# A change to a kernel

A Trainium2 kernel in raw Bass. Each change is traced through the code before it is run; then its result is given, and at the end why.

## The inputs

From the reference program:

~~~python
kernel_name = 'mk_gnn_ffn_d1_gnn_r8_d2da37'
~~~

The reference program's inputs, by name, type and shape:

~~~text
x: float32 [6250, 256]
src: int32 [200000]
dst: int32 [200000]
L0_gnn_W1: float32 [256, 256]
L0_gnn_b1: float32 [256]
L0_gnn_W2: float32 [256, 256]
L0_gnn_b2: float32 [256]
L0_gnn_W3: float32 [256, 256]
L0_gnn_b3: float32 [256]
L0_ffn_attention_mask: float32 [8, 1, 1, 512]
L0_ffn_wr: float32 [256, 1]
L0_ffn_br: float32 [1]
L0_ffn_w1: float32 [256, 1024]
L0_ffn_b1: float32 [1024]
L0_ffn_w2: float32 [1024, 256]
L0_ffn_b2: float32 [256]
~~~

## The kernel

This version passes the check below. Parts that the changes do not touch are left out, as marked.

~~~python
from contextlib import ExitStack
import math
import numpy as np
import concourse.bass as bass
from concourse import mybir
ALU = mybir.AluOpType
ACT = mybir.ActivationFunctionType
AX = mybir.AxisListType
F32 = mybir.dt.float32
F16 = mybir.dt.float16
I32 = mybir.dt.int32
RED = bass.bass_isa.ReduceOp
# ... lines 13 to 25 left out
DENSE = (32, 32, 34)
TD, GATHERED = max(DENSE), min(DENSE)
TWICE = TD - GATHERED
# ... lines 29 to 37 left out
WIDTH_OF = [min((4, 3), key=lambda w: steps_of(t, w) * (400 + TILES * w)) for t in range(TD)]
BASE = [P * t + i for t in range(TD) for i in range(0, P, WIDTH_OF[t])]
WIDTH = [min(WIDTH_OF[t], P - i) for t in range(TD) for i in range(0, P, WIDTH_OF[t])]
QUOTA = [quota(P * t + i, WIDTH_OF[t]) for t in range(TD) for i in range(0, P, WIDTH_OF[t])]
DWIN = len(BASE)
SPARSE0 = DWIN + 1
BASE += [TD * P] + [P * (GATHERED + i) for i in range(TS)]
# ... lines 45 to 54 left out
SBASE = CHD * P
FIRST = [sum(QUOTA[:w]) if w < SPARSE0 else SBASE + sum(QUOTA[SPARSE0:w]) for w in range(WNS + 1)]
SFIRST = [sum(QUOTA[SPARSE0:SPARSE0 + i]) for i in range(TS + 1)]
WINDOW_OF = {FIRST[w] + i: w for w in range(WN) for i in range(QUOTA[w])}
TILE_WINDOW = [BASE.index(P * t) for t in range(TD)] + [DWIN]
DENSE_SETS = sorted(set(DENSE))
IDLE_WINDOWS = [(TILE_WINDOW[d] if d < TD else DWIN, SPARSE0 + d - GATHERED) for d in DENSE_SETS]
# ... lines 62 to 68 left out
BASE_RUNS = runs_of(0, TD, lambda t: WIDTH_OF[t + 1] == WIDTH_OF[t])
# ... lines 70 to 76 left out
TILE_SPANS = [(c, t) for c in range(CHD) for t in range(TD)
# ... lines 78 to 84 left out
def groups_of():
    out = []
    for t in range(TD):
# ... lines 88 to 93 left out
NPAIR = -(-DSTEPS // 2)
RING = 8
EVACS = len(EGROUPS)
PER_TILE = EVACS // TD
ASLOTS = 3
GR = 16
# ... lines 100 to 117 left out
SPARSE_TO = [n * TILES - 30 for n in DENSE]
# ... lines 119 to 121 left out
def merged(layer):
    dense = [(t, i) for t in range(DENSE[layer]) for i in range(TILES)]
    sparse = []
    for t in range(DENSE[layer], TILES):
        sparse += [(t, i) for i in range(1 + steps_gathered(t))] + [None] * PAUSE[layer]
    sparse, n, out = sparse[:-PAUSE[layer]], 0, []
    for d, u in enumerate(dense):
        out.append(u)
        while n < len(sparse) and (d + 1 - SPARSE_FROM[layer]) * len(sparse) >= (n + 1) * (SPARSE_TO[layer] - SPARSE_FROM[layer]):
# ... lines 131 to 134 left out
ORDERS = [sorted(range(TILES), key=lambda t: max(n for n, u in enumerate(s) if u[0] == t)) for s in SEQUENCES]
Q = ORDERS[0] + ORDERS[1] + ORDERS[2]
UNIT = [(l * TILES + ORDERS[l].index(t), i) for l, s in enumerate(SEQUENCES) for t, i in s]
UNITS = len(UNIT)
START = [min(u for u, (p, i) in enumerate(UNIT) if p == q) for q in range(len(Q))]
END = [max(u for u, (p, i) in enumerate(UNIT) if p == q) + 1 for q in range(len(Q))]
SPILL_AT = [END[0], START[TILES] + 150, START[2 * TILES] + 150]
OVER_AT = [SPILL_AT[0] + 45, SPILL_AT[1] + 50, SPILL_AT[2] + 50]
def sum_units():
    out = []
    for q in range(len(Q)):
        u = max(END[q], OVER_AT[q // TILES] + 14)
# ... lines 147 to 153 left out
LATE_TILES = sorted(Q[2 * TILES + k] for k in range(EARLY, TILES))
# ... lines 155 to 180 left out
IS_DENSE = [Q[q] < DENSE[q // TILES] for q in range(len(Q))]
DENSE_Q = [q for q in range(len(Q)) if IS_DENSE[q]]
SPARSE_Q = [q for q in range(len(Q)) if not IS_DENSE[q]]
DENSE_NO = {q: d for d, q in enumerate(DENSE_Q)}
SPARSE_STEP = {q: sum(steps_gathered(Q[p]) for p in SPARSE_Q if p < q) for q in SPARSE_Q}
TILE_PAIR = [FIRST[TILE_WINDOW[n]] // 2 for n in range(TD)] + [NPAIR]
SKEW = 3
EASE = 24
def units_until(n):
    x = n if n <= EASE or not TWICE else EASE + (n - EASE) * (DENSE[0] - 1 - EASE) / (DENSE[0] - EASE)
    x = min(x, DENSE[0] - 1 + (0.3 if n > DENSE[0] else 0))
    t = int(x)
    whole = END[DENSE_Q[t - 1]] if t else 0
    return whole + int((x - t) * (END[DENSE_Q[t]] - whole))
def due_units():
    due = []
    ends = [units_until(n) for n in range(TD)]
    for j in range(NPAIR):
        total = 0
        for n in range(1, TD):
            a, b = TILE_PAIR[n] + SKEW, TILE_PAIR[n + 1] + SKEW
            done = min(max(j + 1 - a, 0), b - a) / (b - a)
            total += int(done * (ends[n] - ends[n - 1]))
        due.append(total)
    return due
DUE = due_units()
SCAN = TILE_PAIR[1]
AHEAD_OF_STEPS, BEFORE = 2, 4
PRODUCT_AT = [t - BEFORE if t < BEFORE else 1 + 2 * (t - BEFORE) for t in range(TILES)]
STATS_BEFORE = 20
EARLY_ROWS = 6
REST_AT, STEPS_FROM, STEPS_AT = 6, 8, 25
NEXT_AT, WORST_AT, ROUNDS_AT = 28, 31, 34
BOUND_AT = (38, 42, 46, 50)
SPILL_FIRST_AT = 82
DIGITS_AT = max(BATCH_AT[-1] + 6, 70)
GE_AT = [DIGITS_AT + 2 + 2 * r for r in range(W + 1)]
SPARSE_DEG_END = DIGITS_AT + 2 + (TS - TWICE + 1) // 2
COUNTED_AT = max(SPARSE_DEG_END, GE_AT[-1] + 2)
COUNTS_AT = COUNTED_AT + 4
SPOTS_OF_AT = COUNTS_AT + 2
DEGREES_AT = SPOTS_OF_AT + 12
DINV_AT = DEGREES_AT + 4
assert BATCH_AT[-1] < SPILL_FIRST_AT < DEGREES_AT
LOW_AT = DINV_AT + 3
SETTLED_OF = [max(b + 1 for b, cs in enumerate(BATCHES) if cs[0] < CHD and cs[0] <= min(2 * j + 1, DSTEPS - 1) // P) if j < SCAN else 0
              for j in range(NPAIR)]
MEASURE_AT = PROD_AT[TILES - 1] + 1
# ... lines 229 to 235 stand in the diff
        out.setdefault(u, []).append(i)
    return out
SUMS = by_unit(SUM_AT)
LOWS = by_unit(PROD_AT[:2 * TILES])
STEP_UNIT = [u for u, (q, i) in enumerate(UNIT) if not IS_DENSE[q] and i]
STEP_TILE = [SFIRST[Q[q] - GATHERED] + i - 1 for q, i in UNIT if not IS_DENSE[q] and i]
STEP_LAYER = [q // TILES for q, i in UNIT if not IS_DENSE[q] and i]
LAYER_STEP = [STEP_LAYER.index(l) for l in range(3)] + [len(STEP_LAYER)]
SPOT_GROUPS = [(g, min(g + 4, LAYER_STEP[l + 1])) for l in range(3) for g in range(LAYER_STEP[l], LAYER_STEP[l + 1], 4)]
SPOT_GROUP_OF = {g: n for n, (a, b) in enumerate(SPOT_GROUPS) for g in range(a, b)}
assert all(STEP_TILE[g] == STEP_TILE[a] + g - a for a, b in SPOT_GROUPS for g in range(a, b))
SPOTS = by_unit([STEP_UNIT[a] - 60 for a, b in SPOT_GROUPS])
NORM_SPACE = 6
XN_FROM = [0] * (len(NORMS) - 1) + [NORMS[-2]]
NORM_TILE = [(g, i) for g, n in enumerate(NORMS) for i in range(n)]
NORM_TILE_AT = [NORM_AT[g] + NORM_SPACE * (i + 1) if g < len(NORMS) - 1 else NORM_AT[g] for g, i in NORM_TILE]
NORM_TILES_OF = by_unit(NORM_TILE_AT)
ROOTED_OF = by_unit([u + 4 if g < len(NORMS) - 1 else u for g, u in enumerate(NORM_AT)])
PAIR_OUT_AT = [u + 70 for u in NORM_AT]
NORMS_OF = by_unit(NORM_AT)
COUNTS_OF = by_unit(COUNT_AT)
ROWS_TURNS = by_unit(ROWS_TURN_AT)
def bank_table():
    banks, before, last, d = [], [], {}, 0
    for q in sorted(range(len(Q)), key=START.__getitem__):
        if not IS_DENSE[q]:
            b = 2
        elif q < TILES:
            b = 2 if Q[q] == 2 else (Q[q] + (Q[q] > 2)) % 2
        else:
            b, d = (3, 4, 5, 0, 1)[d % 5], d + 1
        banks.append((q, b))
        before.append((q, last.get(b, -1)))
        last[b] = q
    return dict(banks), dict(before)
BANK, BANK_BEFORE = bank_table()
SLOT_OF = (3,) + tuple((TD - 4 + m) % ASLOTS for m in range(1, 4))
FREED_BY = {SLOT_OF[m % 4]: max(q for q in DENSE_Q if DENSE_NO[q] - DENSE[0] == m)
            for m in range(len(FETCHED) - 4, len(FETCHED))}
HOT_FREED_BY, W1_FREED_BY, W2_FREED_BY = FREED_BY[2], FREED_BY[0], FREED_BY[3]
assert END[FREED_BY[1]] == UNITS
W1_AT, W2_AT = END[W1_FREED_BY] + 2, END[W2_FREED_BY] + 2
def turn_places():
    hidden = {(0, 3 + i): [s] for i, s in enumerate(BLOCKS[1])} | {(SECOND, 2 + i): [s] for i, s in enumerate(BLOCKS[SECOND + 1])}
    out = {}
    for c in range(2, len(BLOCKS)):
        if c not in (SECOND, SECOND + 1):
            for i, s in enumerate(BLOCKS[c]):
                out.setdefault(BLOCKS[c - 2][min(i, len(BLOCKS[c - 2]) - 1)], []).append(s)
    for i, s in enumerate(BLOCKS[SECOND]):
        out.setdefault(BLOCKS[SECOND - 1][min(i + 1, len(BLOCKS[SECOND - 1]) - 1)], []).append(s)
    return hidden, out
TURN_IN_HIDDEN, TURN_IN_OUT = turn_places()
def choice_ticks():
    at, ticks = 0.0, []
    for c in range(SECOND):
        n = sum(P for s in BLOCKS[c])
        for m in range(HM):
            at += 2 * 4 * n / 2400
            ticks.append((at, "hidden", (c, m)))
        for s in BLOCKS[c - 1] if c else ():
            at += HM * 4 * D / 2400
            ticks.append((at, "out", s))
    return ticks
CHOICE_BEGINS, CHOICE_SPACE = 17.0, 4.0
def choice_places():
    hidden, out, due = {}, {}, CHOICE_BEGINS
    left = list(range(COUNTS_OF_CHOICE + 2))
    for at, kind, place in choice_ticks():
        if left and at >= due:
            k = left.pop(0)
            (hidden if kind == "hidden" else out).setdefault(place, []).append(k)
            due += CHOICE_SPACE if k < COUNTS_OF_CHOICE else 12.0
    assert not left
    return hidden, out
CHOICE_IN_HIDDEN, CHOICE_IN_OUT = choice_places()
STORED_BEFORE = 7
TURNS = by_unit(TURN_AT[:2 * TILES])
EXTRAS = by_unit(EXTRA_AT)
PAIRS_OUT = by_unit(PAIR_OUT_AT)
# ... lines 316 to 323 stand in the diff
CONSTANTS = FIRSTS + 2
LATER_CONSTANTS = 5
ALL_CONSTANTS = CONSTANTS + LATER_CONSTANTS + 8
def build(nc, x, x_turned, dst_rows, dst_over, dst_last, edges, gw, gb, wr, br, w1, b1, w2, b2, out):
    ctx = ExitStack()
    with ctx:
        def sb(name, shape, dt=F32):
            return ctx.enter_context(nc.sbuf_tensor(name, shape, dt))
        pair_dram = nc.dram_tensor("pair_dram", (NP, 2 * D), F32, kind="Internal").ap()
        space = {"a": sb("space_a", [P, TILES * D]), "b": sb("space_b", [P, TILES * D]),
                 "ring": sb("space_ring", [P, ASLOTS * TILES * P // 2]),
                 "tables": sb("space_tables", [P, max(SBASE + SBASE // 2 + RING * (WC + P),
                                               TILES * P // 2 + (KC + 3) * D)]),
                 "rows": sb("space_rows", [P, GR * D]), "work": sb("space_work", [P, 6 * D])}
        ones = sb("ones", [P, P])
        route = sb("route", [P, TILES])
        small, smalli = sb("small", [P, 24]), sb("smalli", [P, 8], I32)
        b1_sb, br_b = sb("b1_sb", [P, HM]), sb("br_b", [P, 1])
        gathered_in = [ctx.enter_context(nc.semaphore(f"gathered_in{i}")) for i in range(SLOTS)]
        graph(nc, ctx, space, gathered_in, ones, route, small, smalli, b1_sb, br_b, x, x_turned, dst_rows, dst_over, dst_last, edges, gw, gb,
              wr, br, w1, b1, w2, b2, pair_dram, out)
def graph(nc, ctx, space, gathered_in, ones, route, small, smalli, b1_sb, br_b, x, x_turned, dst_rows, dst_over, dst_last, edges, gw, gb, wr, br, w1, b1, w2, b2, pair_dram, out):
    def sb(name, shape, dt=F32):
        return ctx.enter_context(nc.sbuf_tensor(name, shape, dt))
    def sem(name):
        return ctx.enter_context(nc.semaphore(name))
    def dram(name, shape, dt=F32):
        return nc.dram_tensor(name, shape, dt, kind="Internal").ap()
    area_a, area_b, area_r, area_t, area_g, area_w = (space[n][:] for n in ("a", "b", "ring", "tables", "rows", "work"))
    adj = dram("adj", (TD, P, TILES * P), F16)
    tab_dram = dram("tab_dram", (WNS, 2 + len(DENSE_SETS)))
    deg_dram = dram("deg_dram", (NP, 1))
    extra = [dram(f"extra{l}", (NP, D)) for l in range(3)]
    row_dram = [dram(f"row_dram{l}", (NP, 2 * D), F16) for l in range(3)]
    over = area_a[:, 0:ET + 1]
    last = area_a[:, ET + 1:ET + 1 + ETILES]
    at = ET + 1 + ETILES
    lesser = [area_t[:, ET + i * ETILES:ET + (i + 1) * ETILES] for i in range(2)]
    which_row = area_a[:, at:at + WNS]
    const_rows = area_a[0:1, at + WNS:at + 3 * WNS].rearrange("p (i w) -> p i w", i=2)
# ... lines 364 to 380 left out
    slots = [area_g[:, i * D:i * D + D].bitcast(F16) for i in range(GR)]
# ... lines 382 to 396 left out
    key = area_t[:, 0:SBASE // 2].bitcast(F16)
# ... lines 398 to 420 left out
    ident, ident16, ones16 = sb("ident", [P, P]), sb("ident16", [P, P], F16), sb("ones16", [P, P], F16)
# ... lines 422 to 464 left out
    xt = [area_b[:, at + c * HALVES * BLOCK * P:at + (c + 1) * HALVES * BLOCK * P].rearrange("p (k n) -> p k n", k=HALVES)
          for c in range(len(BLOCKS))]
    at += len(BLOCKS) * HALVES * BLOCK * P
    spaces = [(area_b, 0, s) for s in BLOCKS[0]]
    spaces += [(area_a, 0, s - len(BLOCKS[0])) for s in range(len(BLOCKS[0]), FIRST_SLOTS)]
    late_a = (TILES * D - (FIRST_SLOTS - BLOCK) * 2 * D - HM * BLOCK * P) // (2 * D)
    spaces += [(area_a, (FIRST_SLOTS - BLOCK) * 2 * D + HM * BLOCK * P, i) for i in range(late_a)]
    spaces += [(area_b, at, i) for i in range(SLOTS - FIRST_SLOTS - late_a)]
    assert at + (SLOTS - FIRST_SLOTS - late_a) * 2 * D <= TILES * D
    rows = [area[:, a + i * 2 * D:a + (i + 1) * 2 * D] for area, a, i in spaces]
    out_sum = area_w[:, 0:2 * D].rearrange("p (i d) -> p i d", i=2)
    product = area_w[:, 2 * D:3 * D]
    tri, tile16, token, bits = sb("tri", [P, P]), sb("tile16", [P, TILES], F16), sb("token", [P, TILES], I32), sb("bits", [P, 15])
    trial_masks = sb("trial_masks", [P, len(ROUNDS), 16], I32)
    list_i, gate, chosen = sb("list_i", [P, SLOTS], I32), sb("gate", [P, SLOTS]), sb("chosen", [P, TILES])
    def choice_views(area, at, n):
        def take(words):
            nonlocal at
            at += words
            return area[:, at - words:at]
        view = {name: take(TILES) for name in ("score", "real", "where")}
        view |= {name: take(2 * TILES) for name in ("zeros", "picked", "column", "ahead", "place")}
        view |= {name: take(TILES).bitcast(I32) for name in ("where_i", "slot_c")}
        view |= {name: take((TILES + 1) // 2).bitcast(F16)[:, 0:TILES] for name in ("slot_c16", "slot_q16")}
        view |= {name: take(16)[:, 0:15] for name in ("tried", "part", "passing")}
        view["kept"] = take(1)
        view |= {name: take(1).bitcast(I32) for name in ("bound", "flip")}
        view["flags"] = take(15 * TILES).rearrange("p (k t) -> p k t", k=15)
        view["own"] = take((TILES * n + 1) // 2).bitcast(F16)[:, 0:TILES * n].rearrange("p (t c) -> p t c", t=TILES)
        view["owned"] = take(TILES * n).bitcast(F16).rearrange("p (t i c) -> p t i c", t=TILES, i=2)
        return view
    choices = [choice_views(area_b, (len(BLOCKS[0]) * 2 + HALVES * BLOCK // 2) * D, CHOICE_SLOTS[0]), choice_views(area_g, 0, CHOICE_SLOTS[1])]
    (c_init, c_pool, c_dve, last_in, over_in, first_in, weights_in, later_in) = (sem(n) for n in (
        "c_init", "c_pool", "c_dve", "last_in", "over_in", "first_weights_in", "weights_in", "later_in"))
    (p_const, p_steps, p_order, p_sum, p_next, p_worst, tab_out, signed) = (sem(n) for n in (
        "p_constants", "p_steps", "p_order", "p_colsum", "p_next", "p_worst", "table_out", "signs_summed"))
    row_in = gathered_in[CH:SLOTS] + [sem(f"row_in{k}") for k in range(WCOLS - SLOTS + CH)]
    pair_in = gathered_in[0:CH]
    x_in = [sem(f"x_in{i}") for i in range(2)]
    xt_in = [sem(f"x_turned_in{g}") for g in range(GROUPS)]
# ... lines 505 to 511 stand in the diff
    old_in, more_rows_in = sem("old_in"), sem("more_rows_in")
    (more_step, more_in, more_ready, more_sum, more_out, overflowed, passed) = (sem(n) for n in (
        "more_step", "more_in", "more_hot", "more_sum", "more_out", "overflowed", "passed"))
    (agg_d, spot, g_used, part_sum, summed, turned_s, relued, product_s, hi_s, lo_s) = (sem(n) for n in (
        "dense_sum", "spot", "gathered_used", "part_sum", "summed", "tile_turned", "relued", "product", "high", "low"))
    a_stored = [sem(f"a_stored{i}") for i in range(ASLOTS)]
    a_in = [sem(f"a_in{i}") for i in range(ASLOTS + 1)]
    g_in = [sem(f"g_in{i}") for i in range(GR)]
    e_in = [sem(f"e_in{i}") for i in range(2)]
    e_scaled = sem("extra_scaled")
    rows_out = [sem(f"rows_out{l}") for l in range(3)]
    xa_in = [sem(f"xa_in{i}") for i in range(2)]
    (m_v, m_p, stat_s, root_s, norm_s, pairs_out, pairs_late, pairs_clear, x_added) = (sem(n) for n in (
        "m_max", "m_all", "stat_step", "root", "xn_ready", "pairs_stored", "late_pairs_stored", "late_pairs_cleared", "x_added"))
    w1_in, w2_in, s_c, s_part, s_count, s_m = (sem(n) for n in (
        "w1_in", "w2_in", "choice_constants", "partial_count", "count_ready", "ties_ready"))
    h_mm, h_act, y_mm, y_out, o_dma, y_t = (sem(n) for n in (
        "hidden_sum", "hidden_ready", "y_ready", "out_ready", "out_stored", "y_read"))
    s_hot, s_list, x_t, x_s = (sem(n) for n in ("slots_hot", "list_ready", "rows_turned", "rows_settled"))
    def ps(name, shape):
        return ctx.enter_context(nc.psum_tensor(name, shape, F32))
    pw = [ps(f"pw{i}", [P, 2, 512]) for i in range(2)]
    ag = [ps(f"ag{i}", [P, 512]) for i in range(3)]
    both = ps("both", [P, 2 * D])
    px = both[:, 0:D]
    ph = [both[:, D:2 * D], pw[1][:, 1, 0:D]]
    spilled = [both[:], pw[1][:, 1, :], pw[1][:, 1, :]]
    consts_1, consts_2 = pw[0][:, 0, 0:WCOLS], pw[0][:, 1, 0:WCOLS]
    next_consts = pw[1][:, 0, 0:2 * WCOLS].rearrange("p (i k) -> p i k", i=2)
    nexts, worst_row = ag[1][:, 64:64 + WCOLS], ag[1][:, 128:256]
    disorder, bound_sum = pw[1][:, 1, 0:1], ag[1][:, 0:D]
    colsum = ag[2][:, 0:D]
    of_steps = [ag[i][:, 0:3 * n].rearrange("p (c i) -> p c i", i=3) for i, n in enumerate((FIRST_CHUNKS, CH - FIRST_CHUNKS))]
    step_counts = ag[1][:, 0:CHD * (W + 1)]
    sparse_degrees = ag[1][0:16, 160:160 + TS * 8]
    degrees = ag[1][:, 300:300 + TILES]
    extra_degrees = ag[0][:, 400:401]
    first_bank = [both[:, 0:D], ag[2][:, 0:D]]
    choice_count, choice_ties = both[:, 0:15], both[:, 64:64 + 4 * TILES]
    listed = [both[:, 320:320 + 2 * n] for n in CHOICE_SLOTS]
# ... lines 552 to 567 left out
    with nc.Block() as block:
        @block.vector
        def _(dve):
# ... lines 571 to 687 left out
            def from_row(r):
                noted(dve.tensor_scalar(ge[:, r, :], key, float(r * TILES), None, ALU.is_ge), f"from {r}")
# ... lines 690 to 731 left out
            def bounds(stage):
# ... lines 733 to 737 left out
                elif stage < 3:
# ... lines 739 to 743 left out
            def one_hots(j):
# ... lines 745 to 751 left out
                dve.tensor_tensor(ohi[:, r, 0:n], iota_two[:, 0:n], key[:, 2 * j:2 * j + 2].unsqueeze(1).broadcast_to([P, n, 2]),
# ... lines 753 to 824 left out
            def norm_tile(k):
# ... lines 826 to 828 left out
                elif i == 0 and g and not XN_FROM[g]:
# ... lines 830 to 874 left out
            def spread(ph):
# ... lines 876 to 892 left out
                done(dve.tensor_tensor(v["own"], iota16[:, 0:n_slots].unsqueeze(1).broadcast_to([P, TILES, n_slots]),
                                       slot_c16.unsqueeze(2).broadcast_to([P, TILES, n_slots]), ALU.is_equal))
                dve.tensor_tensor(v["owned"][:, :, 0], v["own"], tile16[:].unsqueeze(2).broadcast_to([P, TILES, n_slots]), ALU.mult)
                dve.tensor_scalar(v["owned"][:, :, 1], v["own"], part_f[:], None, ALU.mult)
# ... lines 897 to 929 left out
            def choice_part(k):
                if k < COUNTS_OF_CHOICE:
                    after_count(1, k)
                elif k == COUNTS_OF_CHOICE:
# ... lines 934 to 975 left out
            for j in range(SCAN):
# ... lines 977 to 981 left out
                if j in BATCH_AT and j:
                    unpack(BATCH_AT.index(j))
# ... lines 984 to 987 left out
                if j in BOUND_AT:
                    bounds(BOUND_AT.index(j))
# ... lines 990 to 992 left out
                if j in GE_AT:
                    from_row(GE_AT.index(j))
# ... lines 995 to 1018 left out
            while j < NPAIR:
                one_hots(j)
                if j >= LAG:
                    upto(DUE[j - LAG])
# ... lines 1023 to 1037 left out
                if c == SECOND:
                    hidden_turns(c)
        @block.tensor
        def _(pe):
            def turn_batch(b):
                n = len(BATCHES[b])
                pe.wait_ge(c_dve, steps[f"unpacked {b}"])
                if b:
                    pe.wait_ge(settled, b)
                for i in range(n):
                    pe.transpose(ag[0][:, i * P:i * P + P], key_f[b % 2][:, i], ident[:])
                    mm = pe.transpose(ag[0][:, 2 * P + i * P:3 * P + i * P], slo_f[b % 2][:, i], ident[:])
                mm.then_inc(batch_t, 1)
            def product_first(t):
                pe.wait_ge(xt_in[t // KC], 16)
                if t >= 2:
                    pe.wait_ge(l_h, t - 1)
                for f in range(HALVES):
                    mm = pe.matmul(first_bank[t % 2], nodes[:, t, f * P:(f + 1) * P], gw_sb[:, 0, f, :], start=f == 0,
                                   stop=f == HALVES - 1)
                mm.then_inc(l_mm, 1)
            def step(s):
                w, j, i = WINDOW_OF[s], s // 2, s % 2
                v = GROUP_OF[w]
                t, a, b = EGROUPS[v]
                if s == FIRST[a] and v >= 2:
                    pe.wait_ge(evac, v - 1)
                if i == 0:
                    pe.wait_ge(hot, j + 1)
                half, at_c = (w - a) // PER_BANK[WIDTH_OF[t]], (w - a) % PER_BANK[WIDTH_OF[t]] * WIDTH_OF[t] * TILES
                n = WIDTH[w] * TILES
                pe.matmul(pw[v % 2][:, half, at_c:at_c + n], olo[:, j % RING // 2, :, j % 2 * 2 + i], ohi[:, j % RING, 0:n, i],
                          start=s == FIRST[w], stop=s == FIRST[w] + QUOTA[w] - 1, skip_group_check=True).then_inc(used, 1)
            def pair(j):
                for s in range(2 * j, min(2 * j + 2, DSTEPS)):
                    step(s)
            def unit(u):
                q, i = UNIT[u]
                l, t = q // TILES, Q[q]
                if i == 0 and BANK_BEFORE[q] >= 0:
# ... lines 1078 to 1087 stand in the diff
                    a = tiles16[t % ASLOTS if l == 0 else SLOT_OF[(DENSE_NO[q] - DENSE[0]) % 4]]
                    first_of_layer = q % TILES == 0
                    k = ORDERS[l - 1][i] if l and first_of_layer else i
                    if first_of_layer:
                        if l == 0:
# ... lines 1093 to 1099 stand in the diff
                    if i == TILES - 1:
                        mm.then_inc(agg_d, 1)
                else:
                    n = steps_gathered(t)
                    if i == 0:
                        pe.matmul(bank(q), ident16[:], hh[l][:, t, :], start=True, stop=False)
                    else:
                        g = SPARSE_STEP[q] + i - 1
                        pe.wait_ge(g_in[g % GR], 16 * (g // GR + 1))
                        pe.wait_ge(spot, SPOT_GROUP_OF[g] + 1)
                        hot_at = SPOT_GROUP_OF[g] % (HOTS // 4)
                        pe.matmul(bank(q), hots_area[:, hot_at, :, g - SPOT_GROUPS[SPOT_GROUP_OF[g]][0]], slots[g % GR], start=False, stop=i == n).then_inc(g_used, 1)
            def turn_tile(q):
                pe.wait_ge(summed, q + 1)
                pe.wait_ge(lo_s, min(q, TILES))
                if q > TILES:
                    pe.wait_ge(relued, q)
                for f in range(HALVES):
                    mm = pe.transpose(px[:, f * P:(f + 1) * P], u_sb[:, q % 2, f * P:(f + 1) * P], ident[:])
                mm.then_inc(turned_s, 1)
            def product(q):
                l = q // TILES + 1
                pe.wait_ge(relued, q + 1)
                pe.wait_ge(lo_s, q)
                for f in range(HALVES):
                    mm = pe.matmul(ph[l - 1], fresh[:, q % 2, f, :], gw_sb[:, l, f, :], start=f == 0, stop=f == HALVES - 1)
                mm.then_inc(product_s, 1)
            again, inner, n = (pe.alloc_register(r) for r in ("rounds_left", "windows_left", "windows_summed"))
            def spill(l):
                with pe.Fori(0, again):
                    with pe.Fori(0, inner):
                        pe.reg_add(n, n, 1)
                        pe.wait_ge(more_ready, pe.snap(n))
                        pe.sem_inc(passed, 1)
                        if l < 0:
                            mm = pe.matmul(extra_degrees, spot_of(l), ones16[:, 0:1], start=True, stop=True,
                                           skip_group_check=True)
                        else:
                            mm = pe.matmul(spilled[l], spot_of(l), rows_of(l), start=True, stop=True, skip_group_check=True)
                        mm.then_inc(more_sum, 1)
# ... lines 1140 to 1157 left out
            def choice_part(k):
                if k < COUNTS_OF_CHOICE:
                    count_choice(1, k)
                elif k == COUNTS_OF_CHOICE:
# ... lines 1162 to 1164 left out
            def turn(s):
# ... lines 1166 to 1169 left out
                elif s:
# ... lines 1171 to 1202 left out
            def units(limit):
                while at["u"] < limit:
# ... lines 1205 to 1214 left out
                    if at["u"] in SPILL_AT:
                        l = SPILL_AT.index(at["u"])
# ... lines 1217 to 1221 left out
                    while at["turn"] < 2 * TILES and TURN_AT[at["turn"]] <= at["u"]:
                        turn_tile(at["turn"])
                        at["turn"] += 1
                    while at["product"] < 2 * TILES and PROD_AT[at["product"]] <= at["u"]:
# ... lines 1226 to 1273 left out
            for j in range(SCAN):
# ... lines 1275 to 1283 left out
                if j in BATCH_AT and j:
                    turn_batch(BATCH_AT.index(j))
                if j - 1 in BOUND_AT[0:3]:
                    colsums(("squares", "magnitudes 1", "magnitudes 2")[BOUND_AT.index(j - 1)])
# ... lines 1288 to 1294 left out
                if j in PRODUCT_AT:
                    product_first(PRODUCT_AT.index(j))
# ... lines 1297 to 1303 left out
                if j - 1 in GE_AT:
                    r = GE_AT.index(j - 1)
# ... lines 1306 to 1311 left out
                if j == SPOTS_OF_AT:
# ... lines 1313 to 1315 left out
                    pe.matmul(degrees, ident16[:], ones16[:, 0:1].broadcast_to([P, TILES]), start=True, stop=False,
                              skip_group_check=True)
                if SPOTS_OF_AT <= j < DEGREES_AT:
                    per = -(-TD // (DEGREES_AT - SPOTS_OF_AT))
                    for t in range((j - SPOTS_OF_AT) * per, min((j - SPOTS_OF_AT + 1) * per, TD)):
# ... lines 1321 to 1327 left out
                if j == DEGREES_AT:
                    for l in range(8):
                        pe.matmul(degrees[:, TD:TILES], sel[:, l, :], degs[:, TWICE * 8:].rearrange("h (t l) -> h l t", l=8)[:, l], start=False,
# ... lines 1331 to 1340 left out
            while j < NPAIR:
                pair(j)
                units(DUE[j])
# ... lines 1344 to 1361 left out
        def _(act):
            act.preload_act_table(ACT.Sqrt)
            def stat_op(n):
# ... lines 1365 to 1370 left out
                elif i == KC:
                    act.wait_ge(moment, n)
                    ins = act.activation(minus_mean[:, s], total[:, s], ACT.Copy, scale=-1.0 / D)
                elif i < 15:
# ... lines 1375 to 1385 left out
            def settle(b):
# ... lines 1387 to 1393 left out
                else:
                    s = slice(cs[0] * P, (cs[0] + n) * P)
                    act.activation(key[:, s], key_b, ACT.Copy)
# ... lines 1397 to 1399 left out
            def evac_group(v):
                t, a, b = EGROUPS[v]
                if v % PER_TILE == 0 and t >= ASLOTS:
                    if t - ASLOTS < DENSE[0]:
# ... lines 1404 to 1449 left out
            def upto(limit):
                for u in range(at["u"] + 1, limit + 1):
# ... lines 1452 to 1457 left out
                    if u in SPILL_AT:
                        spill(SPILL_AT.index(u))
# ... lines 1460 to 1477 left out
            while done_stats < STATS_BEFORE:
# ... lines 1479 to 1484 left out
            for j in range(SCAN):
                if j in BATCH_AT and j:
                    settle(BATCH_AT.index(j))
# ... lines 1488 to 1491 left out
                if j in PRODUCT_AT:
                    out_first(PRODUCT_AT.index(j))
                while done_stats < min(STATS_BEFORE + (j + 1) * 4 // 3, 16 * GROUPS):
# ... lines 1495 to 1514 left out
                while v < EVACS and (FIRST[EGROUPS[v][2] - 1] + QUOTA[EGROUPS[v][2] - 1] - 1) // 2 <= j:
                    evac_group(v)
                    v += 1
            while v < EVACS:
                upto(DUE[(FIRST[EGROUPS[v][2] - 1] + QUOTA[EGROUPS[v][2] - 1] - 1) // 2 - 1])
# ... lines 1520 to 1533 left out
        def _(pool):
# ... lines 1535 to 1540 left out
            pool.memset(const_rows[:, 0, DWIN:SPARSE0], float(TD * P)).then_inc(c_pool, 1)
# ... lines 1542 to 1563 left out
            pool.tensor_copy(ident16[:], ident[:]).then_inc(c_pool, 1)
# ... lines 1565 to 1599 left out
            def spill(l):
# ... lines 1601 to 1604 left out
                which_set = 2 + DENSE_SETS.index(DENSE[l] if l >= 0 else TD)
# ... lines 1606 to 1616 left out
                        each(pool.tensor_tensor(edge, item[:, 0:1], start_of, ALU.add))
                        each(pool.tensor_scalar(edge_i, edge, float(E), None, ALU.min))
                        pool.indirect_dma_start(pair_i, None, edges, bass.IndirectOffsetOnAxis(edge_i, 0)).then_inc(more_in, 16)
                        each(pool.tensor_tensor(base_of, item[:, 1:2], part_f[:], ALU.add))
                        each(pool.tensor_copy(target_i, base_of))
                        if l < 0:
                            pool.wait_ge(deg_clear, 16)
                        else:
                            pool.wait_ge((stored_0, stored_s, stored_s)[l], 32 if l else 16)
                        pool.indirect_dma_start(more_old[:, 0:width], None, target,
                                                bass.IndirectOffsetOnAxis(target_i, 0)).then_inc(old_in, 16)
                        landed(more_in)
                        if l >= 0:
                            pool.wait_ge(rows_out[l], 16 * (TILES if l else GROUPS))
                            pool.indirect_dma_start(more_rows, None, row_dram[l],
                                                    bass.IndirectOffsetOnAxis(pair_i[:, 1:2], 0)).then_inc(more_rows_in, 16)
                        each(pool.tensor_copy(node, pair_i[:, 0:1]))
                        each(pool.tensor_tensor(node, node, item[:, 1:2], ALU.subtract))
                        each(pool.tensor_scalar(bad, node, wide, 16384.0, ALU.is_ge, ALU.mult))
                        each(pool.tensor_tensor(node, node, bad, ALU.add))
                        each(pool.tensor_scalar(more_hot, iota16[:, 0:P], node, None, ALU.is_equal))
                        if l >= 0:
                            landed(more_rows_in)
                        pool.sem_inc(more_ready, 1)
                        pool.wait_ge(more_out, pool.snap(n))
                        pool.sem_inc(passed, 1)
                        landed(old_in)
                        each(pool.tensor_tensor(more_old[:, 0:width], more_old[:, 0:width], more_sums[:, 0:width], ALU.add))
                        if l >= 0:
                            each(pool.tensor_tensor(more_old, more_old, more_sums[:, D:2 * D], ALU.add))
                        moved(pool.indirect_dma_start(target, bass.IndirectOffsetOnAxis(target_i, 0),
                                                      more_old[:, 0:width], None))
                        each(pool.tensor_scalar(which, which, 1.0, None, ALU.add))
                    each(pool.tensor_scalar(start_of, start_of, float(P), None, ALU.add))
                pool.sem_inc(overflowed, 1)
            def fetch_row(g):
                if g >= GR:
                    pool.wait_ge(g_used, g - GR + 1)
                s = STEP_TILE[g]
                pool.indirect_dma_start(slots[g % GR], None, row_dram[STEP_LAYER[g]],
# ... lines 1657 to 1680 stand in the diff
            pool.iota(tile16[:], pattern=[[1, TILES]], base=0, channel_multiplier=0, **small_ok).then_inc(s_c, 1)
            pool.memset(tri[:], 1.0).then_inc(s_c, 1)
            pool.wait_ge(s_c, 4)
            pool.affine_select(out=tri[:], in_=tri[:], compare_op=ALU.is_gt, fill=0.0, base=0,
                               pattern=[[1, P]], channel_multiplier=-1).then_inc(s_c, 1)
            for r, (low_bit, tests) in enumerate(ROUNDS):
                pool.tensor_scalar(trial_masks[:, r, 0:tests], bits[:, 0:tests], float(1 << low_bit), None, ALU.mult).then_inc(s_c, 1)
            for l in range(1, 3):
                spill(l)
                if l == 1:
                    pool.wait_ge(m_v, 1)
                    pool.partition_all_reduce(small[:, 19:20], small[:, 18:19], P, RED.max).then_inc(m_p, 1)
                for g in range(LAYER_STEP[l], LAYER_STEP[l + 1]):
                    fetch_row(g)
            def fetch_chosen(s):
                n = width(s)
                pool.indirect_dma_start(rows[s][0:n], None, pair_dram,
                                        bass.IndirectOffsetOnAxis(list_i[0:n, s:s + 1], 0)).then_inc(gathered_in[s], 16)
            def store_chosen(s):
                n = width(s)
                pool.wait_ge(y_out, s + 1)
                pool.indirect_dma_start(out, bass.IndirectOffsetOnAxis(list_i[0:n, s:s + 1], 0), rows[s][0:n, D:2 * D],
                                        None).then_inc(o_dma, 16)
            pool.wait_ge(pairs_out, 48 * EARLY)
            pool.wait_ge(c_dve, steps["list 0"])
            for s in BLOCKS[0]:
                fetch_chosen(s)
            pool.wait_ge(agg_d, len(DENSE_Q))
            for s in range(len(BLOCKS[0]), FIRST_SLOTS):
                fetch_chosen(s)
            pool.wait_ge(pairs_late, 48 * (TILES - EARLY))
            for s in range(STORED_BEFORE):
                store_chosen(s)
            pool.wait_ge(c_dve, steps["list 1"])
            for s in range(FIRST_SLOTS, SLOTS):
                fetch_chosen(s)
            for s in range(STORED_BEFORE, SLOTS):
                store_chosen(s)
            pool.wait_ge(o_dma, 16 * SLOTS)
        @block.sync
        def _(sp):
# ... lines 1722 to 1726 left out
                    sp.wait_ge(moment, 16 * (g - 1))
                sp.dma_start(staged[g % 2], x[g * KC * P:(g + 1) * KC * P, :].rearrange("(t p) d -> p t d", p=P)).then_inc(x_in[g % 2], 16)
            for g in range(GROUPS):
                sp.dma_start(nodes[:, g * KC:(g + 1) * KC].rearrange("p t d -> p (t d)"),
                             x_turned[:, g * KC * D:(g + 1) * KC * D]).then_inc(xt_in[g], 16)
                if g < 2:
                    fetch_x(g)
            for l in range(3):
                if l:
                    sp.dma_start(gw_sb[:, l], gw[l].rearrange("(k p) n -> p k n", p=P)).then_inc(weights_in, 16)
                with nc.allow_non_contiguous_dma(reason="a bias of 256 values"):
                    sp.dma_start(gb_sb[:, l], gb[l].rearrange("(k p) -> p k", p=P)).then_inc(weights_in, 16)
                if l < 2:
                    sp.dma_start(bias_rows[l], gb[l].rearrange("(o d) -> o d", o=1).broadcast_to([P, D])).then_inc(weights_in, 16)
            fetch_x(2)
            with nc.allow_non_contiguous_dma(reason="small vectors"):
                sp.dma_start(b1_sb[:], b1.rearrange("(m p) -> p m", p=P)).then_inc(later_in, 16)
            sp.dma_start(br_b[:], br.rearrange("(o d) -> o d", o=1).broadcast_to([P, 1])).then_inc(later_in, 16)
            sp.wait_ge(c_dve, steps["zeros"])
            sp.dma_start(deg_dram.rearrange("(t p) o -> t (p o)", p=P), zeros[0:TILES, 0:P]).then_inc(deg_clear, 16)
            for g in range(3, 5):
                fetch_x(g)
            sp.wait_ge(c_dve, steps["table"])
            with nc.allow_non_contiguous_dma(reason="a table of ranges"):
                sp.dma_start(tab_dram.rearrange("(k p) i -> p k i", p=P), table[:]).then_inc(tab_out, 16)
            for g in range(5, GROUPS):
                fetch_x(g)
            def clear(l, name):
                sp.dma_start(extra[l].rearrange("(t p) d -> p t d", p=P),
                             zeros.unsqueeze(1).broadcast_to([P, TILES, D])).then_inc(name, 16)
            clear(0, stored_0)
            clear(1, stored_s)
            sp.wait_ge(overflowed, 1)
            sp.dma_start(by_tile[:], deg_dram.rearrange("(t p) o -> t (p o)", p=P)).then_inc(deg_back, 16)
            clear(2, stored_s)
            for a, b in LATE_RUNS:
                sp.dma_start(pair_dram[a * P:b * P, :].rearrange("(p t) (i d) -> p (t i) d", p=P, i=2),
                             zeros.unsqueeze(1).broadcast_to([P, 2 * (b - a), D])).then_inc(pairs_clear, 16)
            for g in range(GROUPS):
                sp.wait_ge(lo_1, g * KC + KC)
# ... lines 1767 to 1776 stand in the diff
                before_it = TD - 4 + m
                if m == 0:
                    sp.wait_ge(used, DSTEPS)
                elif m < 4:
                    if before_it < DENSE[0]:
                        sp.wait_ge(agg_d, before_it + 1)
                    sp.wait_ge(a_stored[before_it % ASLOTS], 16 * (before_it // ASLOTS + 1))
                else:
                    sp.wait_ge(agg_d, DENSE[0] + m - 4 + 1)
                if l == 1 or n >= DENSE[1]:
                    sp.wait_ge(a_stored[n % ASLOTS], 16 * (n // ASLOTS + 1))
                slot = SLOT_OF[m % 4]
                sp.dma_start(tiles16[slot].rearrange("p k d -> p (k d)"), adj[n]).then_inc(a_in[slot], 16)
            def fetch_extra(q):
                l, t = q // TILES, Q[q]
                if q % TILES == 0:
                    sp.wait_ge(overflowed, l + 2)
                if q >= 2:
                    sp.wait_ge(part_sum, q - 1)
                sp.dma_start(ep[:, q % 2], extra[l][t * P:t * P + P, :]).then_inc(e_in[q % 2], 16)
                if l == 2:
                    if q < 2 * TILES + 2:
                        sp.wait_ge(product_s, 2 * TILES)
                    else:
                        sp.wait_ge(x_added, q - 2 * TILES - 1)
                    m = P if t < TILES - 1 else LAST
                    sp.dma_start(x_again[0:m, q % 2], x[t * P:t * P + m, :]).then_inc(xa_in[q % 2], 16)
            def store_rows(q):
                l, t = q // TILES + 1, Q[q]
                sp.wait_ge(lo_s, q + 1)
                sp.dma_start(row_dram[l][t * P:t * P + P, :], hh[l][:, t, :]).then_inc(rows_out[l], 16)
            def store_pairs(g):
                if g == EARLY_GROUPS:
                    sp.wait_ge(pairs_clear, 16 * len(LATE_RUNS))
                stored = pairs_out if g < EARLY_GROUPS else pairs_late
                for i in range(NORMS[g]):
                    t = Q[2 * TILES + NORM_FROM[g] + i]
                    m = P if t < TILES - 1 else LAST
                    sp.wait_ge(norm_s, NORM_FROM[g] + i + 1)
                    sp.dma_start(pair_dram[t * P:t * P + P, 0:D], xn[:, XN_FROM[g] + i]).then_inc(stored, 16)
                    sp.dma_start(pair_dram[t * P:t * P + P, D:2 * D], nodes[:, t]).then_inc(stored, 16)
                    sp.dma_start(out[t * P:t * P + m, :], nodes[0:m, t]).then_inc(stored, 16)
            for u in range(UNITS + 300):
                for n in STORES.get(u, ()):
                    store_tile(n)
                if u == FETCH_AT[0]:
# ... lines 1823 to 1870 left out
~~~

## The check

Each version is built for the chip and then run in the instruction-level simulator with its race detector on. The run must end, and the outputs must be finite and agree with the reference within bounds. A version can fail by a data race, a semaphore race, a deadlock, NaN or inf, wrong values, a read of memory that it has not written, or a refusal by the build. The simulator fills memory that was never written with NaN and refuses most reads of bytes that still belong to an earlier tile.

## Change 1, to the kernel above

~~~diff
--- before.py
+++ after.py
@@ -229,7 +229,6 @@
 FETCHED = [(l, n) for l in (1, 2) for n in range(DENSE[l])]
 FETCH_AT = [DUE[-1] if m == 0 or m < 4 and TD - 4 + m >= DENSE[0] else END[DENSE_Q[TD - 4 + m]] if m < 4 else END[DENSE_Q[DENSE[0] + m - 4]]
             for m in range(len(FETCHED))]
-PE_LOOPS = 1
 def by_unit(table):
     out = {}
     for i, u in enumerate(table):
@@ -316,8 +315,9 @@
 EXTRA_INS = by_unit(EXTRA_IN_AT)
 FETCHES = by_unit(FETCH_AT)
 ROWS_OUT = by_unit([u + 8 for u in PROD_AT[:2 * TILES]])
-LOOPS_AT = [START[DENSE_Q[n]] if n < DENSE[0] else DUE[TILE_PAIR[n + 1] - 1] for n in range(TD)]
-STORES = by_unit([END[PE_LOOPS] + 4 if n == PE_LOOPS else DUE[TILE_PAIR[n + 1] - 1] for n in range(TD)])
+LOOPS_AT = [END[DENSE_Q[n]] if n < DENSE[0] else DUE[TILE_PAIR[n + 1] - 1] for n in range(TD)]
+LOOP_ORDER = sorted(range(TD), key=LOOPS_AT.__getitem__)
+STORES = by_unit([u + 8 for u in LOOPS_AT])
 THRESHOLDS = len(BASE_RUNS) + 3
 EPSILON = THRESHOLDS + 1
 FIRSTS = EPSILON + len(STEP_RUNS) + 1
@@ -505,7 +505,6 @@
     (batch_t, settled, counted_s, degs_s, degs_copied, deg_clear, deg_back, deg_s, rooted) = (sem(n) for n in (
         "batch_turned", "settled", "steps_counted", "degrees_of_sparse", "degrees_copied", "degrees_cleared",
         "degrees_back", "degrees_ready", "rooted"))
-    looped_late = sem("loops_added_late")
     (hot, used, evac, looped, stored_0, stored_s) = (sem(n) for n in (
         "hot", "used", "evac", "loops_added", "zeros_stored_first", "zeros_stored"))
     (moment, l_mm, l_h, hi_1, lo_1) = (sem(n) for n in ("moment", "l_product", "l_h", "high_first", "low_first"))
@@ -1078,10 +1077,8 @@
                     pe.wait_ge(summed, BANK_BEFORE[q] + 1)
                 if IS_DENSE[q]:
                     if i == 0:
-                        if l == 0 and t == PE_LOOPS:
+                        if l == 0:
                             pe.wait_ge(evac, PER_TILE * (t + 1))
-                        elif l == 0:
-                            pe.wait_ge(looped, t + (t < PE_LOOPS))
                         else:
                             m = DENSE_NO[q] - DENSE[0]
                             pe.wait_ge(a_in[SLOT_OF[m % 4]], 16 * (m // 4 + 1))
@@ -1093,7 +1090,7 @@
                             pe.wait_ge(lo_1, k + 1)
                         else:
                             pe.wait_ge(lo_s, (l - 1) * TILES + i + 1)
-                    own = l == 0 and t == PE_LOOPS
+                    own = l == 0
                     if own and i == 0:
                         pe.matmul(bank(q), ident16[:], hh[l][:, t, :], start=True, stop=False)
                     mm = pe.matmul(bank(q), a[:, k, :], hh[l][:, k, :], start=i == 0 and not own, stop=i == TILES - 1)
@@ -1657,24 +1654,21 @@
                                         bass.IndirectOffsetOnAxis(src_s[:, s:s + 1], 0)).then_inc(g_in[g % GR], 16)
             def add_loops(n):
                 pool.wait_ge(evac, PER_TILE * (n + 1))
-                if n == PE_LOOPS:
+                if n < DENSE[0]:
                     pool.wait_ge(agg_d, n + 1)
                 a = tiles16[n % ASLOTS][:, n, :]
-                pool.tensor_tensor(a, a, ident16[:], ALU.add).then_inc(looped_late if n == PE_LOOPS else looped, 1)
+                pool.tensor_tensor(a, a, ident16[:], ALU.add).then_inc(looped, 1)
             pool.wait_ge(tab_out, 16)
             spill(-1)
-            add_loops(0)
             spill(0)
-            add_loops(PE_LOOPS + 1)
-            add_loops(PE_LOOPS)
-            n_looped = PE_LOOPS + 2
+            n_looped = 0
             for g in range(LAYER_STEP[1]):
-                while n_looped < TD and LOOPS_AT[n_looped] <= (STEP_UNIT[g - GR] + 40 if g >= GR else LOOPS_AT[1]):
-                    add_loops(n_looped)
+                while n_looped < TD and g >= GR and LOOPS_AT[LOOP_ORDER[n_looped]] <= STEP_UNIT[g - GR]:
+                    add_loops(LOOP_ORDER[n_looped])
                     n_looped += 1
                 fetch_row(g)
             while n_looped < TD:
-                add_loops(n_looped)
+                add_loops(LOOP_ORDER[n_looped])
                 n_looped += 1
             pool.iota(token[:], pattern=[[P, TILES]], base=0, channel_multiplier=1).then_inc(s_c, 1)
             pool.iota(bits[:], pattern=[[1, 15]], base=1, channel_multiplier=0, **small_ok).then_inc(s_c, 1)
@@ -1767,10 +1761,7 @@
                 sp.dma_start(row_dram[0][g * KC * P:(g + 1) * KC * P, :].rearrange("(t p) d -> p t d", p=P),
                              hh[0][:, g * KC:(g + 1) * KC, :]).then_inc(rows_out[0], 16)
             def store_tile(n):
-                if n == PE_LOOPS:
-                    sp.wait_ge(looped_late, 1)
-                else:
-                    sp.wait_ge(looped, n + (n < PE_LOOPS))
+                sp.wait_ge(looped, LOOP_ORDER.index(n) + 1)
                 sp.dma_start(adj[n], tiles16[n % ASLOTS].rearrange("p k d -> p (k d)")).then_inc(a_stored[n % ASLOTS], 16)
             def fetch_tile(m):
                 l, n = FETCHED[m]
~~~

### Trace

1. The diff by hunk.
 - `PE_LOOPS` is removed.
 - `LOOPS_AT` for n < DENSE[0] becomes `END[DENSE_Q[n]]`. `LOOP_ORDER` is new. `STORES` becomes `by_unit([u + 8 for u in LOOPS_AT])`.
 - Semaphore `looped_late` is removed.
 - On TensorE, every dense layer-0 tile now waits on `evac`.
 - On TensorE, `own` now holds for every dense layer-0 tile, so each opens its group with an identity matmul into `bank(q)`.
 - On GpSimd, `add_loops(n)` waits on `agg_d` for every n < 32. The calls move after `spill(0)` and follow `LOOP_ORDER`.
 - On SP, `store_tile(n)` waits `looped >= LOOP_ORDER.index(n) + 1`.

2. Constants: DENSE = (32, 32, 34), TD = 34, GATHERED = 32, TWICE = 2, ASLOTS = 3. `SLOT_OF = (3, (30+1)%3, (30+2)%3, (30+3)%3)` = (3, 1, 2, 0). Tile n of the build phase sits in slot n % 3 until it is stored to `adj[n]`.

3. Is the layer-0 value still A+I? For t in 0..31, TensorE starts with `pe.matmul(bank(q), ident16[:], hh[l][:, t, :], start=True, stop=False)`. The first product then has `start=i == 0 and not own` = False and the last has stop at i = TILES-1. That gives h_t + A·h, one first-matmul clear per group. The tile must not yet hold its identity: `add_loops(n)` waits `agg_d >= n + 1`, and that increment rides on the last matmul of tile n. Layers 1 and 2 fetch `adj[n]`, stored after `looped`. Tiles 32 and 33 are not dense in layer 0 and get the identity before their store. The values are right. The operands match those of the former single `PE_LOOPS` tile, fp16 from SBUF, output in PSUM.

4. Is `hh[0][:, t, :]` written before the identity matmul? The increments of `lo_1` are in lines left out. The first tile of the layer waits per k for every row tile, printed as `pe.wait_ge(lo_1, k + 1)`, but its own identity matmul comes just after the wait for k = `i`. For q = 0, t = 0 and k = 0, the wait `lo_1 >= 1` covers `hh[0][:, 0, :]`. Later tiles follow the complete first tile. This closes.

5. The order of the loops. `units_until(31)`: x = 24 + 7·7/8 = 30.125. `units_until(32)`: x = 31, which gives END of tile 30. `units_until(33)`: min(31.875, 31.3) = 31.3, which gives END[30] plus 0.3 of the distance to END[31] (indices of dense tiles). DUE reaches ends[n] three pairs after tile n's pairs end.
 - LOOPS_AT[32] = DUE[TILE_PAIR[33]-1], just short of END[30].
 - LOOPS_AT[33] = DUE[NPAIR-1] = DUE[-1], just short of END[30] + 0.3 tile.
 - LOOPS_AT[31] = END[31], later than both.
 So `LOOP_ORDER` ends 29, 32, 30, 33, 31. `by_unit` keeps ascending n for equal units, and so does the stable sort. `looped` has only GpSimd as incrementer and rises in this order, so `LOOP_ORDER.index(n) + 1` names the right addition. There is no semaphore race here.

6. Can GpSimd block TensorE? `add_loops(n)` comes before `fetch_row(g)` once LOOPS_AT[n] <= STEP_UNIT[g-16]. The previous row's wait was for step g-17, at a unit below LOOPS_AT[n]. TensorE therefore has every row it needs below END[n], and `agg_d` can reach n + 1. For g < 16 no loop is added and no row waits. For the middle case n = 10, END[10] falls due at about TILE_PAIR[12]+3, while tile 13 (same slot) is evacuated only after TILE_PAIR[13], so slack remains. `spill(0)` needs TensorE at END[0], which needs only the evacuation of tile 0. This side closes.

7. Does the evacuation of tile n+3 find its slot free? The `agg_d` condition in `evac_group` is visible in part, and the wait on `a_stored` sits in the lines left out. The store of tile n follows `looped`, which follows `agg_d`, so a slot reuse ordered by the store is also ordered after the matmuls.

8. SP walks `for u in range(UNITS + 300)`, and at each u issues `store_tile(n)` for `STORES.get(u)` first, with the fetches later. Is any fetch waiting on a store that SP itself issues later? `FETCH_AT` is unchanged:
 - m = 0: DUE[-1]
 - m = 1: TD-4+1 = 31 < 32, so END[DENSE_Q[31]]
 - m = 2: 32 >= 32, so DUE[-1]
 - m = 3: 33 >= 32, so DUE[-1]

9. `fetch_tile(3)`: before_it = 33, so it waits `a_stored[0] >= 16 * (33 // 3 + 1)` = 192. Slot 0's stores are tiles 0, 3, ..., 33, twelve in all, so the store of tile 33 is required. That store now stands at LOOPS_AT[33] + 8 = DUE[-1] + 8, while the fetch stands at DUE[-1]. Before the change the store stood at `DUE[TILE_PAIR[34] - 1]` = DUE[-1], the same u, and stores come first in the loop body. Now SP would wait for 192 while holding at most 176, with the twelfth store behind the wait in its own stream.

10. `fetch_tile(1)`: before_it = 31. It waits `agg_d >= 32` and `a_stored[1] >= 16 * (31 // 3 + 1)` = 176, eleven stores for tiles 1, 4, ..., 31. Store 31 is now at END[31] + 8 and the fetch at END[31]. The same self-wait appears, independently of the first. Formerly store 31 stood at DUE[TILE_PAIR[32]-1], well before END[31].

11. Could the dispatch shift the fetches? The lines after `if u == FETCH_AT[0]:` are left out, but `FETCHES = by_unit(FETCH_AT)` keys by these units without an offset, and the visible test compares u with FETCH_AT[0] directly. An offset of 8 or more on the fetches would be needed to escape, and none is printed.

12. Consequence: SP stops, layer 1 never receives its tile in slot 0 or slot 1, and TensorE waits on `a_in[SLOT_OF[m % 4]]` for ever. Memory accesses before that point are ordered by `agg_d`, `looped` and `a_stored`, and the arithmetic is sound, so no earlier failure appears. The forecast is a hang on every schedule, with the unseen dispatch lines as the only doubt.

Verdict before the run: it deadlocks (chance of passing: 17 in 100).

### Result

The version deadlocked.

~~~text
DeadlockException: Deadlock detected!
simulate(): machine quiescent with 48 timeline(s) still parked — deadlock:
  core 0 I-13678: parked on SemWait { wait: SyncWait { sync_type: semaphore, id: 197, ant_name: Some("a_in1"), wait_mode: sem_ge_imm, wait_value: Some(16), wait_reg: None }, receive_overhead_ns: 29 }
  core 0 I-13695: 
~~~

## Trying a fix

Steps 9 and 10 found it. The message's `a_in1` wait for 16 matches the slot-1 fetch, `fetch_tile(1)`; the remaining entries are cut. Every store must precede its dependent fetch on SP, and removing the `u + 8` delay serves both while leaving `FETCH_AT` alone.

~~~diff
--- before.py
+++ after.py
@@ -318,5 +318,5 @@
 LOOPS_AT = [END[DENSE_Q[n]] if n < DENSE[0] else DUE[TILE_PAIR[n + 1] - 1] for n in range(TD)]
 LOOP_ORDER = sorted(range(TD), key=LOOPS_AT.__getitem__)
-STORES = by_unit([u + 8 for u in LOOPS_AT])
+STORES = by_unit(LOOPS_AT)
 THRESHOLDS = len(BASE_RUNS) + 3
 EPSILON = THRESHOLDS + 1
~~~

Stores 33 and 31 now share the units of fetches 3 and 1, and the printed SP loop issues stores first. Each store waits only for its `LOOP_ORDER` addition, which needs `agg_d` or evacuation work before that unit. No count or storage grows. The risk is a left-out SP operation now behind an earlier store wait, or a later fault the hang hid; success is likely. Chance of passing: 77 in 100.

The patched version passed the check.

The pass supports the trace's steps 9 and 10, but no run separates the two self-waits; the patched version was not run on a chip. It cures both by issuing stores 33 and 31 before their fetches, giving up only the added `u + 8` delay. "Each store waits only for its `LOOP_ORDER` addition" is too narrow: the `looped` count includes every earlier addition. `add_loops` waits on `evac` always, and on `agg_d` too for n < 32.

## Why change 1 failed

A wait cannot be met by a store issued later in the same stream. The change put store 33 at `DUE[-1] + 8` and store 31 at `END[31] + 8`, each 8 units behind the fetch that waits for it. Before the change, store 33 shared its unit with `fetch_tile(3)` and stores came first in the loop body, while store 31 stood before END[31]. By the printed units, fetch 3 likely stops SP first.

A chip would hang too, by the code's own order; not run.

The trace in hindsight. The forecast was right. Steps 9 and 10 decided it, and both recounts hold. One remark in step 6 is too narrow: by `DUE`, TensorE reaches END[0] only after the first pairs of tile 2, so `spill(0)` also needs evacuations of tile 1, not only that of tile 0. Tiles 1 and 2 are below `ASLOTS` and reuse no slot, so the step's conclusion stands. Step 7 rested on left-out lines: the printed text has only `if t - ASLOTS < DENSE[0]`, with neither the `agg_d` nor the `a_stored` wait. Step 11 assumed fetch dispatch without an offset, also unprinted; the parked wait agrees with it. The result supports step 12 but does not separate step 9's fault from step 10's.

To carry over. When a change moves stores, or the waits for them, in a statically ordered queue, recompute the place of every transfer in that queue that waits on those stores' semaphore, and check that each required store is issued before the wait.
